# A change to a kernel

A Trainium2 kernel in Tile for eight cores. Each change is traced through the code before it is run; then its result is given, and at the end why.

## The inputs

From the reference program:

~~~python
kernel_name = 'mk_seq_preln_d1_jaxref_r4_11a00e'
~~~

The reference program's inputs, by name, type and shape, before any split over the cores:

~~~text
L0_attn_x: bfloat16 [2, 2048, 1024]
L0_attn_Wq_d: bfloat16 [1024, 12]
L0_attn_bq_d: bfloat16 [12]
L0_attn_W_qk: bfloat16 [12, 128]
L0_attn_b_qk: bfloat16 [128]
L0_attn_Wkv_d: bfloat16 [1024, 4]
L0_attn_bkv_d: bfloat16 [4]
L0_attn_Wv_u: bfloat16 [4, 1024]
L0_attn_bv_u: bfloat16 [1024]
L0_attn_Wo: bfloat16 [1024, 1024]
L0_attn_bo: bfloat16 [1024]
L0_ffn_lora_A: bfloat16 [8, 16, 1024]
L0_ffn_lora_B: bfloat16 [8, 1024, 16]
L0_ffn_W: bfloat16 [1024, 1024]
L0_ffn_bias: bfloat16 [1024]
L0_ffn_lora_weights: bfloat16 [8]
~~~

## The kernel

This version passes the check below.

~~~python
from contextlib import ExitStack
import numpy as np
import ml_dtypes
import concourse.bass as bass
from concourse import mybir
F32 = mybir.dt.float32
BF = mybir.dt.bfloat16
I16 = mybir.dt.int16
I32 = mybir.dt.int32
AF = mybir.ActivationFunctionType
OP = mybir.AluOpType
AX = mybir.AxisListType
ALPHA, GAMMA, FIT = 0.50390625, 0.25, 0.7535041
SAFE_SCORE = 70.0
ALL = [list(range(8))]
CORES = ("core_a", "core_b", "hbm")
bf = ml_dtypes.bfloat16
def input_shard_spec():
    return {
        "L0_attn_x": ("core_a", ("core_b", "hbm"), None),
        "L0_ffn_W": (None, CORES),
        "L0_ffn_lora_A": (None, None, CORES),
    }
def _constants():
    shift = round(-128.0 * np.log2(FIT) * 4) / 4
    c1 = np.zeros((128, 428), np.float32)
    c1[:, 0:128] = np.eye(128)
    selk = c1[0:5, 128:256]
    for j in range(4):
        for l in range(4):
            selk[1 + l, 32 * j + l] = 0.5 if j < 3 else 64.0
        selk[0, 32 * j + 4] = 1.0 if j < 3 else 184.0
    selk[0, 96 + 5] = 16256.0
    selk[0, 96 + 6] = 0.6640625
    selk[0, 96 + 7] = shift
    for l in range(4):
        c1[l, 256 + l] = 2.0
    c1[4, 260:288] = 1.0
    for g in range(1, 4):
        c1[0:13, 300 + 32 * g : 313 + 32 * g] = np.eye(13)
    c1 = c1.astype(bf)
    f = np.zeros((128, 5), np.float32)
    f[:, 0] = 1.0
    f[96:100, 0] = 1.0 / np.log(2.0)
    for h in range(4):
        f[32 * h : 32 * h + 32, 1 + h] = 1.0
    c1[:, 288:298] = f.view(np.uint16).view(bf)
    wqc = np.zeros((128, 8, 4, 32), np.float32)
    for g in range(1, 4):
        wqc[32 * g + 12, :, :, 5] = 1.0
        wqc[32 * g + 12, :, :, 7] = 1.0
    pair = np.tile(np.eye(64, dtype=np.float32) / 1024, (2, 2))
    return c1, wqc.reshape(128, 1024).astype(bf), pair
def kernel(tc, ins, outs):
    nc = tc.nc
    PE, ACT, DVE, POOL = nc.tensor, nc.scalar, nc.vector, nc.gpsimd
    c1_np, wqc_np, pair_np = _constants()
    c_1 = nc.inline_tensor(c1_np, name="c_1")
    c_wq = nc.inline_tensor(wqc_np, name="c_wq")
    c_pair = nc.inline_tensor(pair_np, name="c_pair")
    x_d = ins["L0_attn_x"].rearrange("a s d -> (a s) d")
    out_d = outs[0].rearrange("b s d -> (b s) d").rearrange("(c t p) (h f) -> t h p c f", c=8, t=8, p=64, h=2)
    with ExitStack() as es:
        cp = es.enter_context(tc.tile_pool(name="const", bufs=1))
        wk = es.enter_context(tc.tile_pool(name="work", bufs=2))
        ps = es.enter_context(tc.tile_pool(name="ps", bufs=1, space=bass.MemoryType.PSUM))
        es.enter_context(tc.manual_schedule())
        def bank(tag, dt=F32, n=1, bufs=1):
            w = 512 * n * (1 if dt == F32 else 2)
            return ps.tile([128, w], dt, tag=tag, bufs=bufs, name="ps" + tag)
        def psA(dt=F32):
            return bank("A", dt, 2, 2)
        def psD(dt=F32):
            return bank("D", dt, 1, 2)
        def psV(dt=F32):
            return bank("V", dt)
        def psE(dt=F32):
            return bank("E", dt)
        ACT.preload_act_table_set("natural_log_exp_and_others")
        bsel = nc.tensor.partition_id() // 4
        x_sb = [cp.tile([128, 1024], BF, name=f"x{t}") for t in range(4)]
        c1 = cp.tile([128, 428], BF, name="c1")
        ident = c1[:, 0:128]
        selk = c1[0:5, 128:256]
        selv = c1[0:32, 256:288]
        repl = c1[0:13, 300:428]
        qsc = c1[:, 288:290].bitcast(F32)
        maskb = c1[:, 290:298].bitcast(F32)
        wd = cp.tile([128, 8, 18], BF, name="wd")
        bd = cp.tile([128, 17], BF, name="bd")
        wqk = cp.tile([13, 128], BF, name="wqk")
        wq = cp.tile([128, 8, 4, 32], BF, name="wq")
        POOL.memset(wd[:, :, 12:13], 0.0)
        POOL.memset(wd[:, :, 17:18], 1.0 / 1024)
        POOL.memset(bd[:, 12:13], 1.0)
        nc.sync.dma_start(out=x_sb[0][:], in_=x_d[0:128, :])
        ACT.dma_start(out=c1[:], in_=c_1[:, :])
        ACT.dma_start(out=wd[:, :, 0:12], in_=ins["L0_attn_Wq_d"].rearrange("(p c) n -> p c n", p=128))
        ACT.dma_start(out=wd[:, :, 13:17], in_=ins["L0_attn_Wkv_d"].rearrange("(p c) n -> p c n", p=128))
        nc.sync.dma_start(out=x_sb[1][:], in_=x_d[128:256, :])
        nc.sync.dma_start(out=x_sb[2][:], in_=x_d[256:384, :])
        nc.sync.dma_start(out=x_sb[3][:], in_=x_d[384:512, :])
        nc.sync.dma_start(out=bd[:, 0:12], in_=ins["L0_attn_bq_d"][None, :].broadcast_to([128, 12]))
        nc.sync.dma_start(out=bd[:, 13:17], in_=ins["L0_attn_bkv_d"][None, :].broadcast_to([128, 4]))
        nc.sync.dma_start(out=wqk[0:12, :], in_=ins["L0_attn_W_qk"][:, :])
        nc.sync.dma_start(out=wqk[12:13, :], in_=ins["L0_attn_b_qk"][None, :])
        nc.sync.dma_start(out=wq[:].rearrange("k h j r -> k (h j r)"), in_=c_wq[:, :])
        eps = cp.tile([128, 1], F32, name="eps")
        POOL.memset(eps[:], 1e-5)
        onesd = cp.tile([128, 128], BF, name="onesd")
        POOL.memset(onesd[:], 1.0 / 1024)
        wdc = cp.tile([128, 8, 18], BF, name="wdc")
        POOL.memset(wdc[:, :, 17:18], 1.0 / 1024)
        cb = cp.tile([128, 4, 128], BF, name="cb")
        POOL.memset(cb[:], 0.0)
        ones = cp.tile([128, 128], BF, name="ones")
        POOL.memset(ones[:], 1.0)
        ss = cp.tile([128, 4], F32, name="ss")
        junk = cp.tile([128, 1024], BF, name="junk")
        xT = [wk.tile([128, 8, 128], BF, name="xT", tag="P", bufs=13) for t in range(4)]
        pm = psE()
        cps = psV()
        def down(t):
            for c in range(8):
                PE.matmul(cps[:, t * 32 : t * 32 + 18], xT[t][:, c, :], wdc[:, c, :], start=(c == 0), stop=(c == 7))
        for t in range(4):
            tr = (psD, psD, psA, psA)[t](BF)
            xv = x_sb[t][:].rearrange("p (k c) -> p c k", c=8)
            for c in range(8):
                PE.transpose(tr[:, c * 128 : (c + 1) * 128], xv[:, c, :], ident)
            if t == 0:
                for c in range(8):
                    PE.matmul(pm[:, 0:17], onesd[:], wd[:, c, 0:17], start=(c == 0), stop=(c == 7))
            ACT.activation(junk[:], x_sb[t][:], AF.Square, accum_out=ss[:, t : t + 1])
            DVE.tensor_copy(xT[t][:].rearrange("p c t -> p (c t)"), tr[:, 0:1024])
            if t == 0:
                DVE.tensor_tensor(wdc[:, :, 0:17], wd[:, :, 0:17],
                                  pm[:, None, 0:17].broadcast_to([128, 8, 17]), OP.subtract)
            if t == 2:
                PE.matmul(pm[:, 128:256], repl, wqk[:], start=True, stop=True, skip_group_check=True)
                for a in range(2):
                    DVE.tensor_copy(wq[:, a * 4 : a * 4 + 4, :, 0:4],
                                    pm[:, 128:256].rearrange("k (a j b l) -> k a b j l", a=2, j=4, b=4)[:, a])
            if t >= 1:
                down(t - 1)
        down(3)
        wsq = cp.tile([13, 128], BF, name="wsq")
        POOL.tensor_tensor(wsq[:], wqk[:], wqk[:], OP.mult)
        cv = cps[:, 0:128].rearrange("p (t n) -> p t n", t=4)
        mm = cp.tile([128, 4], F32, name="mm")
        mu = cp.tile([128, 4], F32, name="mu")
        var = cp.tile([128, 4], F32, name="var")
        r1 = cp.tile([128, 4], F32, name="r1")
        cf = cp.tile([128, 4, 17], F32, name="cf")
        DVE.tensor_copy(mu[:], cv[:, :, 17])
        DVE.tensor_tensor(mm[:], mu[:], mu[:], OP.mult)
        DVE.scalar_tensor_tensor(var[:], ss[:], 1.0 / 1024, mm[:], OP.mult, OP.subtract)
        ACT.activation(r1[:], var[:], AF.Ln, bias=eps[:])
        ACT.activation(r1[:], r1[:], AF.Exp, scale=-0.5)
        DVE.tensor_tensor(cf[:], cv[:, :, 0:17], r1[:, :, None].broadcast_to([128, 4, 17]), OP.mult)
        DVE.tensor_tensor(cb[:, :, 0:5], cf[:, :, 12:17], bd[:, None, 12:17].broadcast_to([128, 4, 5]), OP.add)
        DVE.tensor_tensor(cb[:, :, 32:128].rearrange("p t (g n) -> p t g n", g=3)[:, :, :, 0:13],
                          cf[:, :, None, 0:13].broadcast_to([128, 4, 3, 13]),
                          bd[:, None, None, 0:13].broadcast_to([128, 4, 3, 13]), OP.add)
        pq = psD(BF)
        for t in range(4):
            PE.transpose(pq[:, t * 128 : (t + 1) * 128], cb[:, t, :], ident)
        cq = cp.tile([128, 512], BF, name="cq")
        DVE.tensor_copy(cq[:], pq[:, 0:512])
        kall = cp.tile([5, 8, 512], BF, name="kall")
        with tc.collective(replica_groups=ALL, shared_outs=[kall[:]], sems=1) as cc:
            (recv,) = cc.sems
            cc.remote_dma_broadcast_einops(kall[:], cq[0:5, :], remote_sem=recv, repeat="R p f -> S p R f")
            cc.wait_inc(recv, 16, acquire=[kall[:]])
        qf = cp.tile([128, 8, 512], BF, name="qf")
        def q_mm(dsts):
            for hb in range(8):
                for g, (tt, dst) in enumerate(dsts):
                    r = slice(32 + 32 * g, 45 + 32 * g)
                    PE.matmul(dst[:, hb * 64 : (hb + 1) * 64], wq[r, hb, :, :].rearrange("k j r -> k (j r)"),
                              cq[r, tt * 64 : (tt + 1) * 64], start=(hb == 0), stop=(hb == 7), skip_group_check=True)
        qa, qb = psA(), psA()
        qd, qd2, qe, qv_ = psD(), psD(), psE(), psV()
        q_mm([(0, qa[:, 0:512]), (1, qa[:, 512:1024]), (4, qd)])
        ACT.activation(qf[:, 0:2, :].rearrange("p a f -> p (a f)"), qa[:], AF.Copy, scale=qsc)
        DVE.tensor_scalar(qf[:, 4, :], qd[:], qsc, None, OP.mult)
        sqc = cp.tile([128, 4, 45], F32, name="sqc")
        nr = cp.tile([128, 2, 4], F32, name="nr")
        nrm = cp.tile([128, 2], BF, name="nrm")
        DVE.tensor_tensor(sqc[:], cb[:, :, 0:45], cb[:, :, 0:45], OP.mult)
        DVE.tensor_reduce(nr[:, 0, :], sqc[:, :, 32:45], AX.X, OP.add)
        DVE.tensor_reduce(nr[:, 1, :], sqc[:, :, 1:5], AX.X, OP.add)
        DVE.tensor_reduce(nrm[:], nr[:], AX.X, OP.max)
        q_mm([(2, qb[:, 0:512]), (3, qb[:, 512:1024]), (5, qd2)])
        PE.matmul(qe[0:1, 0:128], ones[0:13, 0:1], wsq[:], start=True, stop=True)
        for s in range(2):
            PE.matmul(qe[0:1, 128 + s * 128 : 256 + s * 128], nrm[:, s : s + 1], ident, start=True, stop=True)
        ACT.activation(qf[:, 2:4, :].rearrange("p a f -> p (a f)"), qb[:], AF.Copy, scale=qsc)
        sm = cp.tile([1, 8], F32, name="sm")
        wn = cp.tile([1, 32], F32, name="wn")
        DVE.tensor_reduce(sm[:, 0:2], qe[0:1, 128:384].rearrange("p (s f) -> p s f", s=2), AX.X, OP.max)
        kn = cp.tile([1, 2], BF, name="kn")
        DVE.tensor_copy(kn[:], sm[:, 1:2].broadcast_to([1, 2]))
        knall = cp.tile([1, 8, 2], BF, name="knall")
        with tc.collective(replica_groups=ALL, shared_outs=[knall[:]], sems=1) as cc:
            (recv2,) = cc.sems
            cc.remote_dma_broadcast_einops(knall[:], kn[:], remote_sem=recv2, repeat="R p f -> S p R f")
            cc.wait_inc(recv2, 16, acquire=[knall[:]])
        DVE.tensor_reduce(wn[:], qe[0:1, 0:128].rearrange("p (h l) -> p h l", l=4), AX.X, OP.add)
        DVE.tensor_reduce(sm[:, 2:3], wn[:], AX.X, OP.max)
        DVE.tensor_tensor(sm[:, 3:4], sm[:, 2:3], sm[:, 0:1], OP.mult)
        DVE.tensor_scalar(qf[:, 5, :], qd2[:], qsc, None, OP.mult)
        kf = cp.tile([128, 2048], BF, name="kf")
        ka, kb = psA(), psA()
        for g in range(4):
            dst = (ka, kb)[g // 2][:, (g % 2) * 512 : (g % 2) * 512 + 512]
            PE.matmul(dst, selk, kall[:, bass.ds(bsel * 4 + g, 1), :], start=True, stop=True)
            if g % 2 == 0:
                ACT.copy(kf[:, g * 512 : (g + 1) * 512], dst)
            else:
                DVE.tensor_copy(kf[:, g * 512 : (g + 1) * 512], dst)
        qe2 = psE()
        q_mm([(6, qe2), (7, qv_)])
        DVE.tensor_scalar(qf[:, 6, :], qe2[:], qsc, None, OP.mult)
        ACT.activation(qf[:, 7, :], qv_[:], AF.Copy, scale=qsc)
        flag = cp.tile([1, 1], I32, name="flag")
        DVE.tensor_reduce(sm[:, 4:5], knall[:].rearrange("p r f -> p (r f)"), AX.X, OP.max)
        DVE.tensor_scalar(flag[:], sm[:, 4:5], sm[:, 3:4], 4.0 * SAFE_SCORE * SAFE_SCORE, OP.mult, OP.is_gt)
        need = nc.values_load(flag[:], min_val=0, max_val=1)
        with tc.If(need):
            qall = qf[:].rearrange("p a f -> p (a f)")
            with tc.For_i(0, 64) as i:
                qs = wk.tile([128, 64], BF, name="qs")
                DVE.tensor_copy(qs[:], qall[:, bass.ds(i * 64, 64)])
                mx = wk.tile([64, 4, 4], F32, name="mx")
                for j in range(4):
                    rows = slice(32 * j, 32 * j + 4)
                    for g in range(2):
                        pa = psA()
                        for s in range(2):
                            PE.matmul(pa[0:64, s * 512 : (s + 1) * 512], qs[rows, :],
                                      kf[rows, (2 * g + s) * 512 : (2 * g + s + 1) * 512], start=True, stop=True)
                        DVE.tensor_reduce(mx[:, j, g : g + 1], pa[0:64, :], AX.X, OP.max)
                    DVE.tensor_tensor(mx[:, j, 2:3], mx[:, j, 0:1], mx[:, j, 1:2], OP.max)
                z4 = wk.tile([64, 128], BF, name="z4")
                DVE.memset(z4[:], 0.0)
                DVE.tensor_scalar(z4[:, 4:128:32], mx[:, :, 2], -1.0, None, OP.mult)
                DVE.tensor_scalar(z4[:, 100:101], mx[:, 3, 2:3], -np.log(2.0) / 128, None, OP.mult)
                DVE.tensor_copy(z4[:, 102:103], z4[:, 100:101])
                pd = psD()
                PE.matmul(pd[:, 0:64], z4[:], ident[0:64, 0:64], start=True, stop=True)
                DVE.tensor_tensor(qall[:, bass.ds(i * 64, 64)], qs[:], pd[:, 0:64], OP.add)
        v_act = cp.tile([128, 16, 32], BF, name="v_act")
        v_al = cp.tile([128, 16, 32], BF, name="v_al")
        v_ga = cp.tile([128, 16, 32], BF, name="v_ga")
        def v_feat():
            pv = psE()
            for c in range(16):
                PE.matmul(pv[:, c * 32 : (c + 1) * 32], kf[0:32, c * 128 : (c + 1) * 128], selv,
                          start=(c == 0), stop=(c == 15), skip_group_check=True)
            DVE.tensor_copy(v_act[:].rearrange("p c l -> p (c l)"), pv[:])
            DVE.tensor_scalar(v_al[:], v_act[:], ALPHA, None, OP.mult)
            DVE.tensor_scalar(v_ga[:], v_act[:], GAMMA, None, OP.mult)
        w_sb = cp.tile([128, 8, 128], BF, name="w_sb")
        a_sb = cp.tile([128, 128], BF, name="a_sb")
        coefb = cp.tile([128, 1], BF, name="coefb")
        b_sb = cp.tile([128, 8, 128], BF, name="b_sb")
        wo_sb = cp.tile([128, 8, 1024], BF, name="wo_sb")
        wv_sb = cp.tile([4, 1024], BF, name="wv_sb")
        bv_sb = cp.tile([128, 8], BF, name="bv_sb")
        bo_sb = cp.tile([1, 1024], BF, name="bo_sb")
        fb = cp.tile([128, 512], BF, name="fb")
        x2 = cp.tile([128, 8, 512], BF, name="x2")
        pair = cp.tile([128, 128], F32, name="pair")
        POOL.tensor_copy(w_sb[0:1, 0, 0:1], knall[0:1, 0, 0:1])
        nc.sync.dma_start(out=w_sb[:], in_=ins["L0_ffn_W"].rearrange("(c p) d -> p c d", p=128))
        nc.sync.dma_start(out=a_sb[:], in_=ins["L0_ffn_lora_A"].rearrange("n r d -> (n r) d"))
        nc.sync.dma_start(out=coefb[:], in_=ins["L0_ffn_lora_weights"][:, None].broadcast_to([8, 16]))
        nc.sync.dma_start(out=b_sb[:], in_=ins["L0_ffn_lora_B"].rearrange("n (p c) r -> p n (c r)", p=128))
        nc.sync.dma_start(out=wv_sb[:], in_=ins["L0_attn_Wv_u"][:, :])
        nc.sync.dma_start(out=wo_sb[:], in_=ins["L0_attn_Wo"].rearrange("(c p) d -> p c d", p=128))
        nc.sync.dma_start(out=bv_sb[:], in_=ins["L0_attn_bv_u"].rearrange("(c p) -> p c", p=128))
        nc.sync.dma_start(out=bo_sb[:], in_=ins["L0_attn_bo"][None, :])
        nc.sync.dma_start(out=pair[:], in_=c_pair[:, :])
        nc.sync.dma_start(out=fb[:], in_=ins["L0_ffn_bias"].rearrange("(h f) -> h f", h=2)[:, None, :].broadcast_to([2, 64, 512]))
        x_h = x_d.rearrange("(t p) (h f) -> h p t f", p=64, h=2)
        for h in range(2):
            nc.sync.dma_start(out=x2[h * 64 : h * 64 + 64], in_=x_h[h])
        bt = cp.tile([128, 1024], BF, name="bt")
        a_s = cp.tile([128, 128], BF, name="a_s")
        wsh = cp.tile([128, 1024], BF, name="wsh")
        weff = cp.tile([128, 8, 1024], BF, name="weff")
        wcomb = cp.tile([128, 1024], BF, name="wcomb")
        brow = cp.tile([1, 1024], BF, name="brow")
        hold = {}
        def w_bt():
            coef = cp.tile([128, 1], F32, name="coef")
            POOL.tensor_scalar(coef[:], coefb[:], 2.0, None, OP.mult)
            POOL.tensor_scalar(a_s[:], a_sb[:], coef[:], None, OP.mult)
            p = psE(BF)
            for c in range(8):
                PE.transpose(p[:, c * 128 : (c + 1) * 128], b2[:, c, :, :].rearrange("p n r -> p (n r)"), ident)
            DVE.tensor_copy(bt[:].rearrange("k (p c) -> k c p", c=8), p[:].rearrange("k (c p) -> k c p", c=8))
        def w_eff(h):
            p = psE()
            for q in range(4):
                PE.matmul(p[:, q * 128 : (q + 1) * 128], w_sb[:, h * 4 + q, :], ident, start=(q == 0), stop=False,
                          skip_group_check=True)
            PE.matmul(p[:], a_s[:], bt[:, h * 512 : (h + 1) * 512], start=False, stop=True, skip_group_check=True)
            DVE.tensor_copy(wsh[:, h * 512 : (h + 1) * 512], p[:])
        def w_gather():
            with tc.collective(replica_groups=ALL, shared_outs=[weff[:]], sems=1) as cc:
                (recv,) = cc.sems
                cc.remote_dma_broadcast_einops(weff[:], wsh[:], remote_sem=recv, repeat="R p f -> S p R f")
                cc.wait_inc(recv, 16, acquire=[weff[:]])
        def w_vb():
            p = psE(BF)
            for c in range(8):
                PE.transpose(p[:, c * 4 : c * 4 + 4], wv_sb[:, c * 128 : (c + 1) * 128], ident[0:4, 0:4])
            wvt = cp.tile([128, 8, 4], BF, name="wvt")
            DVE.tensor_copy(wvt[:], p[:, 0:32].rearrange("p (c l) -> p c l", c=8))
            for a in range(2):
                w4 = wvb[:, 528 * a : 528 * a + 640].rearrange("p (j s) -> p j s", s=160)
                for h in range(4):
                    POOL.tensor_scalar(w4[:, :, h * 4 : h * 4 + 4], wvt[:, a * 4 : a * 4 + 4, :], maskb[:, h : h + 1],
                                       None, OP.mult)
        def w_comb(h, q):
            if q == 0:
                hold["p"] = psE()
            p = hold["p"]
            for c in range(q * 2, q * 2 + 2):
                PE.matmul(p[:], wvb[:, c * 128 : (c + 1) * 128], wo_sb[:, c, h * 512 : (h + 1) * 512],
                          start=(c == 0), stop=(c == 7))
            if q == 3:
                DVE.tensor_copy(wcomb[:, h * 512 : (h + 1) * 512], p[:])
        def w_brow(h, q):
            if q == 0:
                hold["p"] = psE()
            p = hold["p"]
            for c in range(q * 2, q * 2 + 2):
                PE.matmul(p[0:1, :], bv_sb[:, c : c + 1], wo_sb[:, c, h * 512 : (h + 1) * 512],
                          start=(c == 0), stop=(c == 7))
            if q == 3:
                DVE.tensor_tensor(brow[:, h * 512 : (h + 1) * 512], p[0:1, :], bo_sb[:, h * 512 : (h + 1) * 512], OP.add)
        b2 = cp.tile([128, 8, 8, 16], BF, name="b2")
        wvb = cp.tile([128, 1168], BF, name="wvb")
        def w_pre():
            POOL.memset(wvb[:], 0.0)
            POOL.tensor_copy(b2[:].rearrange("p c n r -> p n c r"), b_sb[:].rearrange("p n (c r) -> p n c r", c=8))
        bg = [None, v_feat] + [None] * 8 + [w_pre] + [None] * 3 + [w_bt] + [None] * 3 + [lambda: w_eff(0), None, None]
        bg += [lambda: w_eff(1), None, None, w_gather, w_vb, None, None, None]
        for f in (w_comb, w_brow):
            for h in range(2):
                for q in range(4):
                    bg.append(lambda f=f, h=h, q=q: f(h, q))
                bg += [None, None]
        def epilogue(t, ctxT):
            x1 = wk.tile([128, 512], BF, name="x1")
            x1c = wk.tile([128, 512], BF, name="x1c")
            xb = wk.tile([128, 512], BF, name="xb")
            x1T = wk.tile([128, 4, 128], BF, name="x1T")
            st = wk.tile([128, 4], F32, name="st")
            osb = wk.tile([128, 512], BF, name="osb")
            gj = wk.tile([128, 128], F32, name="gj")
            def e3():
                p = psE()
                for h in range(2):
                    PE.matmul(p[h * 64 : h * 64 + 64, :], ctxT[:], wcomb[:, h * 512 : (h + 1) * 512],
                              start=True, stop=False, skip_group_check=True)
                for h in range(2):
                    PE.matmul(p[h * 64 : h * 64 + 64, :], ones[0:1, 0:64], brow[:, h * 512 : (h + 1) * 512],
                              start=False, stop=True, skip_group_check=True)
                DVE.scalar_tensor_tensor(x1[:], p[:], 1.0, x2[:, t, :], OP.mult, OP.add, accum_out=st[:, 0:1])
                POOL.tensor_tensor(xb[:], x1[:], fb[:], OP.add)
            def e4():
                p = psE()
                PE.matmul(p[:, 0:1], pair[:], st[:, 0:1], start=True, stop=True)
                DVE.tensor_scalar(x1c[:], x1[:], p[:, 0:1], None, OP.subtract)
            def e4b():
                p = psE(BF)
                for c in range(4):
                    PE.transpose(p[:, c * 128 : (c + 1) * 128], x1c[:, c * 128 : (c + 1) * 128], ident)
                DVE.tensor_copy(x1T[:].rearrange("p c t -> p (c t)"), p[:, 0:512])
            def e5():
                p = psE()
                for c in range(4):
                    PE.matmul(p[:, 0:128], x1T[:, c, :], x1T[:, c, :], start=(c == 0), stop=(c == 3))
                DVE.tensor_tensor_reduce(gj[:], p[:, 0:128], ident, 1.0, 0.0, OP.mult, OP.add, st[:, 1:2])
            def e6():
                p = psE()
                PE.matmul(p[:, 0:1], pair[:], st[:, 1:2], start=True, stop=True)
                ACT.activation(st[:, 2:3], p[:, 0:1], AF.Ln, bias=eps[:])
                ACT.activation(st[:, 3:4], st[:, 2:3], AF.Exp, scale=-0.5)
            def e7(q):
                if q == 0:
                    hold["f"] = psE()
                p = hold["f"]
                for c in range(q * 2, q * 2 + 2):
                    for h in range(2):
                        PE.matmul(p[h * 64 : h * 64 + 64, :], x1T[:, c % 4, (c // 4) * 64 : (c // 4) * 64 + 64],
                                  weff[:, c, h * 512 : (h + 1) * 512], start=(c == 0), stop=(c == 7),
                                  skip_group_check=True)
                if q == 3:
                    DVE.scalar_tensor_tensor(osb[:], p[:], st[:, 3:4], xb[:], OP.mult, OP.add)
            def e8():
                ev = wk.tile([128, 8, 512], BF, name="ev", bufs=3)
                with tc.collective(replica_groups=ALL, shared_outs=[ev[:]], sems=1) as cc:
                    (recv,) = cc.sems
                    cc.remote_dma_broadcast_einops(ev[:], osb[:], remote_sem=recv, repeat="R p f -> S p R f")
                    cc.wait_inc(recv, 16, acquire=[ev[:]])
                for h in range(2):
                    nc.sync.dma_start(out=out_d[t, h], in_=ev[h * 64 : h * 64 + 64])
            return [None, None, e3, None, e4, None, e4b, None, e5, None, e6] + [
                lambda q=q: e7(q) for q in range(4)] + [None, e8]
        LAG = 9
        T = 8
        Ps, Ds, V = {}, {}, {}
        cur = {}
        def scores(m):
            tt, s = m // 24, m % 24
            A = psA()
            units = [((2 * s + u) // 3, (2 * s + u) % 3) for u in range(2)]
            for u, (kc, j) in enumerate(units):
                PE.matmul(A[:, u * 512 : (u + 1) * 512], kf[32 * j : 32 * j + 32, kc * 128 : (kc + 1) * 128],
                          qf[32 * j : 32 * j + 32, tt, :], start=True, stop=True)
            for kc in range(16):
                if dstep(tt, kc) == s:
                    D = psD()
                    PE.matmul(D[:], kf[96:128, kc * 128 : (kc + 1) * 128], qf[96:128, tt, :], start=True, stop=True)
                    if kc % 2 == 0:
                        cur["u"] = wk.tile([128, 2, 512], I16, name="u", tag="u", bufs=3)
                    DVE.tensor_scalar(cur["u"][:, kc % 2, :], D[:], 0.0, None, OP.max)
                    if kc % 2 == 1:
                        expd(tt, kc // 2)
            P = wk.tile([128, 1024], BF, name="P", tag="P", bufs=13)
            ACT.activation(P[:], A[:], AF.Exp)
            Ps[m] = (P, units)
        def dstep(tt, kc):
            return kc * 3 // 2 if tt < T - 1 else kc * 5 // 4
        def expd(tt, q):
            u = cur["u"][:].rearrange("p k f -> p (k f)")
            z = wk.tile([128, 1024], I16, name="z", tag="z", bufs=3)
            e = wk.tile([128, 1024], I16, name="e", tag="e", bufs=6)
            d = wk.tile([128, 1024], BF, name="d", tag="d", bufs=6)
            DVE.tensor_scalar(z[:], u, 127, 0x3F80, OP.bitwise_and, OP.bitwise_or)
            DVE.tensor_scalar(e[:], u, -128, None, OP.bitwise_and)
            POOL.tensor_tensor(d[:], u.bitcast(BF), z[:].bitcast(BF), OP.mult)
            Ds[tt, q] = (e, d)
        def av(m):
            tt, s = m // 24, m % 24
            if s == 0:
                V[tt] = psV()
            v = V[tt]
            q = s // 3
            e, d = Ds[tt, q]
            work = []
            for h, x, w in ((0, e, v_al), (0, d, v_ga), (1, e, v_al), (1, d, v_ga)):
                work.append((3, w[:, 2 * q + h, :], x[:].bitcast(BF)[:, h * 512 : (h + 1) * 512]))
            dv = ([], work[0:2], work[2:4])[s % 3]
            P, units = Ps.pop(m)
            mm = dv[0:1] + [(j, v_act[:, kc, :], P[:, u * 512 : (u + 1) * 512]) for u, (kc, j) in enumerate(units)]
            for j, w, x in mm + dv[1:]:
                PE.matmul(v[32 * j : 32 * j + 32, :], w, x, start=(tt, j) not in cur, stop=False, skip_group_check=True)
                cur[tt, j] = 1
        def finish(tt):
            ctxT = wk.tile([128, 64], BF, name="ctxT")
            vt = wk.tile([128, 16, 32], F32, name="vt")
            rec = wk.tile([128, 16], F32, name="rec")
            ctx = wk.tile([128, 2, 8, 4], BF, name="ctx")
            DVE.transpose(vt[:].rearrange("p c l -> p (c l)"), V[tt][:])
            DVE.reciprocal(rec[:], vt[:, :, 4])
            DVE.tensor_tensor(ctx[:].rearrange("p t h l -> p h t l"),
                              vt[:].rearrange("p (h t) l -> p h t l", t=2)[:, :, :, 0:4],
                              rec[:].rearrange("p (h t) -> p h t", t=2)[:, :, :, None].broadcast_to([128, 8, 2, 4]),
                              OP.mult)
            DVE.transpose(ctxT[:], ctx[:].rearrange("p t h l -> p (t h l)"))
            return ctxT
        N = 24 * T
        queue = []
        for m in range(N + 40):
            if m < N:
                scores(m)
                queue.append((m, m + LAG + (2 if m % 24 == 0 and m else 0) - max(0, (m - N + 24) // 4)))
            busy = False
            if bg and m >= 1:
                f = bg.pop(0)
                if f:
                    f()
                    busy = True
            done = 0
            while queue and (queue[0][1] <= m or m >= N) and done < (1 if busy else 2):
                k, _ = queue.pop(0)
                av(k)
                done += 1
                if k % 24 == 23:
                    tt = k // 24
                    bg += epilogue(tt, finish(tt))
                    break
            if m >= N and not queue:
                break
        for f in bg:
            if f:
                f()
~~~

## The check

Each version is built for the chip and then run in the instruction-level simulator with its race detector on. The run must end, and the outputs must be finite and agree with the reference within bounds. A version can fail by a data race, a semaphore race, a deadlock, NaN or inf, wrong values, a read of memory that it has not written, or a refusal by the build. The simulator fills memory that was never written with NaN and refuses most reads of bytes that still belong to an earlier tile. Tile gives a tile its slot at its first write; tiles of one tag take their slots in the order in which the code first writes them, while other ready work may be reordered; a deadlock over slots is found when the kernel is built.

## Change 1, to the kernel above

~~~diff
--- before.py
+++ after.py
@@ -50,11 +50,12 @@
         wqc[32 * g + 12, :, :, 5] = 1.0
         wqc[32 * g + 12, :, :, 7] = 1.0
     pair = np.tile(np.eye(64, dtype=np.float32) / 1024, (2, 2))
-    return c1, wqc.reshape(128, 1024).astype(bf), pair
+    return c1[:, 0:128].copy(), c1[:, 128:].copy(), wqc.reshape(128, 1024).astype(bf), pair
 def kernel(tc, ins, outs):
     nc = tc.nc
     PE, ACT, DVE, POOL = nc.tensor, nc.scalar, nc.vector, nc.gpsimd
-    c1_np, wqc_np, pair_np = _constants()
+    c0_np, c1_np, wqc_np, pair_np = _constants()
+    c_0 = nc.inline_tensor(c0_np, name="c_0")
     c_1 = nc.inline_tensor(c1_np, name="c_1")
     c_wq = nc.inline_tensor(wqc_np, name="c_wq")
     c_pair = nc.inline_tensor(pair_np, name="c_pair")
@@ -79,13 +80,14 @@
         ACT.preload_act_table_set("natural_log_exp_and_others")
         bsel = nc.tensor.partition_id() // 4
         x_sb = [cp.tile([128, 1024], BF, name=f"x{t}") for t in range(4)]
-        c1 = cp.tile([128, 428], BF, name="c1")
-        ident = c1[:, 0:128]
-        selk = c1[0:5, 128:256]
-        selv = c1[0:32, 256:288]
-        repl = c1[0:13, 300:428]
-        qsc = c1[:, 288:290].bitcast(F32)
-        maskb = c1[:, 290:298].bitcast(F32)
+        ident_t = cp.tile([128, 128], BF, name="ident")
+        ident = ident_t[:]
+        c1 = cp.tile([128, 300], BF, name="c1")
+        selk = c1[0:5, 0:128]
+        selv = c1[0:32, 128:160]
+        repl = c1[0:13, 172:300]
+        qsc = c1[:, 160:162].bitcast(F32)
+        maskb = c1[:, 162:170].bitcast(F32)
         wd = cp.tile([128, 8, 18], BF, name="wd")
         bd = cp.tile([128, 17], BF, name="bd")
         wqk = cp.tile([13, 128], BF, name="wqk")
@@ -93,13 +95,14 @@
         POOL.memset(wd[:, :, 12:13], 0.0)
         POOL.memset(wd[:, :, 17:18], 1.0 / 1024)
         POOL.memset(bd[:, 12:13], 1.0)
-        nc.sync.dma_start(out=x_sb[0][:], in_=x_d[0:128, :])
-        ACT.dma_start(out=c1[:], in_=c_1[:, :])
-        ACT.dma_start(out=wd[:, :, 0:12], in_=ins["L0_attn_Wq_d"].rearrange("(p c) n -> p c n", p=128))
+        nc.sync.dma_start(out=ident_t[:], in_=c_0[:, :])
+        ACT.dma_start(out=x_sb[0][:], in_=x_d[0:128, :])
+        nc.sync.dma_start(out=wd[:, :, 0:12], in_=ins["L0_attn_Wq_d"].rearrange("(p c) n -> p c n", p=128))
         ACT.dma_start(out=wd[:, :, 13:17], in_=ins["L0_attn_Wkv_d"].rearrange("(p c) n -> p c n", p=128))
         nc.sync.dma_start(out=x_sb[1][:], in_=x_d[128:256, :])
         nc.sync.dma_start(out=x_sb[2][:], in_=x_d[256:384, :])
         nc.sync.dma_start(out=x_sb[3][:], in_=x_d[384:512, :])
+        nc.sync.dma_start(out=c1[:], in_=c_1[:, :])
         nc.sync.dma_start(out=bd[:, 0:12], in_=ins["L0_attn_bq_d"][None, :].broadcast_to([128, 12]))
         nc.sync.dma_start(out=bd[:, 13:17], in_=ins["L0_attn_bkv_d"][None, :].broadcast_to([128, 4]))
         nc.sync.dma_start(out=wqk[0:12, :], in_=ins["L0_attn_W_qk"][:, :])
@@ -136,16 +139,17 @@
             if t == 0:
                 DVE.tensor_tensor(wdc[:, :, 0:17], wd[:, :, 0:17],
                                   pm[:, None, 0:17].broadcast_to([128, 8, 17]), OP.subtract)
-            if t == 2:
-                PE.matmul(pm[:, 128:256], repl, wqk[:], start=True, stop=True, skip_group_check=True)
-                for a in range(2):
-                    DVE.tensor_copy(wq[:, a * 4 : a * 4 + 4, :, 0:4],
-                                    pm[:, 128:256].rearrange("k (a j b l) -> k a b j l", a=2, j=4, b=4)[:, a])
-            if t >= 1:
-                down(t - 1)
+            if t >= 2:
+                down(t - 2)
+        down(2)
         down(3)
+        pw = psE()
+        PE.matmul(pw[:, 0:128], repl, wqk[:], start=True, stop=True)
         wsq = cp.tile([13, 128], BF, name="wsq")
         POOL.tensor_tensor(wsq[:], wqk[:], wqk[:], OP.mult)
+        for a in range(2):
+            ACT.copy(wq[:, a * 4 : a * 4 + 4, :, 0:4],
+                     pw[:, 0:128].rearrange("k (a j b l) -> k a b j l", a=2, j=4, b=4)[:, a])
         cv = cps[:, 0:128].rearrange("p (t n) -> p t n", t=4)
         mm = cp.tile([128, 4], F32, name="mm")
         mu = cp.tile([128, 4], F32, name="mu")
@@ -182,8 +186,9 @@
         qa, qb = psA(), psA()
         qd, qd2, qe, qv_ = psD(), psD(), psE(), psV()
         q_mm([(0, qa[:, 0:512]), (1, qa[:, 512:1024]), (4, qd)])
+        q_mm([(2, qb[:, 0:512]), (3, qb[:, 512:1024]), (5, qd2)])
         ACT.activation(qf[:, 0:2, :].rearrange("p a f -> p (a f)"), qa[:], AF.Copy, scale=qsc)
-        DVE.tensor_scalar(qf[:, 4, :], qd[:], qsc, None, OP.mult)
+        ACT.activation(qf[:, 2:4, :].rearrange("p a f -> p (a f)"), qb[:], AF.Copy, scale=qsc)
         sqc = cp.tile([128, 4, 45], F32, name="sqc")
         nr = cp.tile([128, 2, 4], F32, name="nr")
         nrm = cp.tile([128, 2], BF, name="nrm")
@@ -191,13 +196,12 @@
         DVE.tensor_reduce(nr[:, 0, :], sqc[:, :, 32:45], AX.X, OP.add)
         DVE.tensor_reduce(nr[:, 1, :], sqc[:, :, 1:5], AX.X, OP.add)
         DVE.tensor_reduce(nrm[:], nr[:], AX.X, OP.max)
-        q_mm([(2, qb[:, 0:512]), (3, qb[:, 512:1024]), (5, qd2)])
         PE.matmul(qe[0:1, 0:128], ones[0:13, 0:1], wsq[:], start=True, stop=True)
         for s in range(2):
             PE.matmul(qe[0:1, 128 + s * 128 : 256 + s * 128], nrm[:, s : s + 1], ident, start=True, stop=True)
-        ACT.activation(qf[:, 2:4, :].rearrange("p a f -> p (a f)"), qb[:], AF.Copy, scale=qsc)
         sm = cp.tile([1, 8], F32, name="sm")
         wn = cp.tile([1, 32], F32, name="wn")
+        DVE.tensor_scalar(qf[:, 4, :], qd[:], qsc, None, OP.mult)
         DVE.tensor_reduce(sm[:, 0:2], qe[0:1, 128:384].rearrange("p (s f) -> p s f", s=2), AX.X, OP.max)
         kn = cp.tile([1, 2], BF, name="kn")
         DVE.tensor_copy(kn[:], sm[:, 1:2].broadcast_to([1, 2]))
@@ -206,26 +210,26 @@
             (recv2,) = cc.sems
             cc.remote_dma_broadcast_einops(knall[:], kn[:], remote_sem=recv2, repeat="R p f -> S p R f")
             cc.wait_inc(recv2, 16, acquire=[knall[:]])
+        kf = cp.tile([128, 2048], BF, name="kf")
+        ka, kb = psA(), psA()
+        for g in range(4):
+            PE.matmul((ka, kb)[g // 2][:, (g % 2) * 512 : (g % 2) * 512 + 512], selk,
+                      kall[:, bass.ds(bsel * 4 + g, 1), :], start=True, stop=True)
+        qe2 = psD()
+        q_mm([(6, qe2), (7, qv_)])
+        ACT.copy(kf[:, 0:512], ka[:, 0:512])
+        DVE.tensor_copy(kf[:, 512:1024], ka[:, 512:1024])
+        ACT.copy(kf[:, 1024:1536], kb[:, 0:512])
+        DVE.tensor_copy(kf[:, 1536:2048], kb[:, 512:1024])
         DVE.tensor_reduce(wn[:], qe[0:1, 0:128].rearrange("p (h l) -> p h l", l=4), AX.X, OP.add)
         DVE.tensor_reduce(sm[:, 2:3], wn[:], AX.X, OP.max)
         DVE.tensor_tensor(sm[:, 3:4], sm[:, 2:3], sm[:, 0:1], OP.mult)
-        DVE.tensor_scalar(qf[:, 5, :], qd2[:], qsc, None, OP.mult)
-        kf = cp.tile([128, 2048], BF, name="kf")
-        ka, kb = psA(), psA()
-        for g in range(4):
-            dst = (ka, kb)[g // 2][:, (g % 2) * 512 : (g % 2) * 512 + 512]
-            PE.matmul(dst, selk, kall[:, bass.ds(bsel * 4 + g, 1), :], start=True, stop=True)
-            if g % 2 == 0:
-                ACT.copy(kf[:, g * 512 : (g + 1) * 512], dst)
-            else:
-                DVE.tensor_copy(kf[:, g * 512 : (g + 1) * 512], dst)
-        qe2 = psE()
-        q_mm([(6, qe2), (7, qv_)])
-        DVE.tensor_scalar(qf[:, 6, :], qe2[:], qsc, None, OP.mult)
-        ACT.activation(qf[:, 7, :], qv_[:], AF.Copy, scale=qsc)
         flag = cp.tile([1, 1], I32, name="flag")
         DVE.tensor_reduce(sm[:, 4:5], knall[:].rearrange("p r f -> p (r f)"), AX.X, OP.max)
         DVE.tensor_scalar(flag[:], sm[:, 4:5], sm[:, 3:4], 4.0 * SAFE_SCORE * SAFE_SCORE, OP.mult, OP.is_gt)
+        ACT.activation(qf[:, 7, :], qv_[:], AF.Copy, scale=qsc)
+        ACT.activation(qf[:, 6, :], qe2[:], AF.Copy, scale=qsc)
+        DVE.tensor_scalar(qf[:, 5, :], qd2[:], qsc, None, OP.mult)
         need = nc.values_load(flag[:], min_val=0, max_val=1)
         with tc.If(need):
             qall = qf[:].rearrange("p a f -> p (a f)")
@@ -291,8 +295,11 @@
         wsh = cp.tile([128, 1024], BF, name="wsh")
         weff = cp.tile([128, 8, 1024], BF, name="weff")
         wcomb = cp.tile([128, 1024], BF, name="wcomb")
-        brow = cp.tile([1, 1024], BF, name="brow")
-        hold = {}
+        browp = cp.tile([128, 2, 512], BF, name="browp")
+        bb = cp.tile([128, 512], BF, name="bb")
+        bvp = cp.tile([128, 8, 32], BF, name="bvp")
+        sel4 = cp.tile([128, 64], BF, name="sel4")
+        keep = {}
         def w_bt():
             coef = cp.tile([128, 1], F32, name="coef")
             POOL.tensor_scalar(coef[:], coefb[:], 2.0, None, OP.mult)
@@ -326,34 +333,47 @@
                                        None, OP.mult)
         def w_comb(h, q):
             if q == 0:
-                hold["p"] = psE()
-            p = hold["p"]
+                keep["p"] = psE()
+            p = keep["p"]
             for c in range(q * 2, q * 2 + 2):
                 PE.matmul(p[:], wvb[:, c * 128 : (c + 1) * 128], wo_sb[:, c, h * 512 : (h + 1) * 512],
                           start=(c == 0), stop=(c == 7))
             if q == 3:
                 DVE.tensor_copy(wcomb[:, h * 512 : (h + 1) * 512], p[:])
-        def w_brow(h, q):
-            if q == 0:
-                hold["p"] = psE()
-            p = hold["p"]
-            for c in range(q * 2, q * 2 + 2):
-                PE.matmul(p[0:1, :], bv_sb[:, c : c + 1], wo_sb[:, c, h * 512 : (h + 1) * 512],
-                          start=(c == 0), stop=(c == 7))
-            if q == 3:
-                DVE.tensor_tensor(brow[:, h * 512 : (h + 1) * 512], p[0:1, :], bo_sb[:, h * 512 : (h + 1) * 512], OP.add)
+        def w_brow(h):
+            sl = slice(h * 512, (h + 1) * 512)
+            p = psE()
+            for k in range(2):
+                for g in range(4):
+                    c = 4 * k + g
+                    PE.matmul(p[32 * g : 32 * g + 32, :], bvp[:, c, :], wo_sb[:, c, sl], start=(k == 0),
+                              stop=(k == 1 and g > 0), skip_group_check=True)
+            PE.matmul(p[0:32, :], ident[0:1, 0:32], bo_sb[:, sl], start=False, stop=True, skip_group_check=True)
+            DVE.tensor_copy(browp[:, h, :], p[:])
+        def w_bb():
+            p = psE()
+            for h in range(2):
+                PE.matmul(p[h * 64 : h * 64 + 64, :], sel4[:], browp[:, h, :], start=True, stop=True,
+                          skip_group_check=True)
+            DVE.tensor_copy(bb[:], p[:])
+        def w_x2(t):
+            POOL.tensor_tensor(x2[:, t, :], x2[:, t, :], bb[:], OP.add)
         b2 = cp.tile([128, 8, 8, 16], BF, name="b2")
         wvb = cp.tile([128, 1168], BF, name="wvb")
         def w_pre():
             POOL.memset(wvb[:], 0.0)
+            POOL.memset(bvp[:], 0.0)
+            POOL.tensor_copy(bvp[:, :, 0], bv_sb[:])
+            POOL.memset(sel4[:], 0.0)
+            for g in range(4):
+                POOL.memset(sel4[32 * g : 32 * g + 1, :], 1.0)
             POOL.tensor_copy(b2[:].rearrange("p c n r -> p n c r"), b_sb[:].rearrange("p n (c r) -> p n c r", c=8))
-        bg = [None, v_feat] + [None] * 8 + [w_pre] + [None] * 3 + [w_bt] + [None] * 3 + [lambda: w_eff(0), None, None]
-        bg += [lambda: w_eff(1), None, None, w_gather, w_vb, None, None, None]
-        for f in (w_comb, w_brow):
-            for h in range(2):
-                for q in range(4):
-                    bg.append(lambda f=f, h=h, q=q: f(h, q))
-                bg += [None, None]
+        Z = (0, None)
+        bg = [Z, (400, v_feat)] + [Z] * 6 + [(0, w_pre)] + [Z] * 3 + [(600, w_bt), Z, Z]
+        bg += [(650, lambda: w_eff(0)), Z, (650, lambda: w_eff(1)), Z, (0, w_gather), (300, w_vb), Z, Z]
+        for h in range(2):
+            bg += [(635, lambda h=h, q=q: w_comb(h, q)) for q in range(4)] + [Z]
+        bg += [(900, lambda: w_brow(0)), Z, (900, lambda: w_brow(1)), Z, (372, w_bb), Z, (0, lambda: w_x2(0))]
         def epilogue(t, ctxT):
             x1 = wk.tile([128, 512], BF, name="x1")
             x1c = wk.tile([128, 512], BF, name="x1c")
@@ -361,31 +381,26 @@
             x1T = wk.tile([128, 4, 128], BF, name="x1T")
             st = wk.tile([128, 4], F32, name="st")
             osb = wk.tile([128, 512], BF, name="osb")
-            gj = wk.tile([128, 128], F32, name="gj")
+            gj = wk.tile([128, 512], BF, name="gj")
             def e3():
                 p = psE()
                 for h in range(2):
                     PE.matmul(p[h * 64 : h * 64 + 64, :], ctxT[:], wcomb[:, h * 512 : (h + 1) * 512],
                               start=True, stop=False, skip_group_check=True)
-                for h in range(2):
-                    PE.matmul(p[h * 64 : h * 64 + 64, :], ones[0:1, 0:64], brow[:, h * 512 : (h + 1) * 512],
-                              start=False, stop=True, skip_group_check=True)
                 DVE.scalar_tensor_tensor(x1[:], p[:], 1.0, x2[:, t, :], OP.mult, OP.add, accum_out=st[:, 0:1])
                 POOL.tensor_tensor(xb[:], x1[:], fb[:], OP.add)
             def e4():
                 p = psE()
                 PE.matmul(p[:, 0:1], pair[:], st[:, 0:1], start=True, stop=True)
                 DVE.tensor_scalar(x1c[:], x1[:], p[:, 0:1], None, OP.subtract)
+                DVE.tensor_tensor_reduce(gj[:], x1c[:], x1c[:], 1.0, 0.0, OP.mult, OP.add, st[:, 1:2])
+                if t < 7:
+                    w_x2(t + 1)
             def e4b():
                 p = psE(BF)
                 for c in range(4):
                     PE.transpose(p[:, c * 128 : (c + 1) * 128], x1c[:, c * 128 : (c + 1) * 128], ident)
                 DVE.tensor_copy(x1T[:].rearrange("p c t -> p (c t)"), p[:, 0:512])
-            def e5():
-                p = psE()
-                for c in range(4):
-                    PE.matmul(p[:, 0:128], x1T[:, c, :], x1T[:, c, :], start=(c == 0), stop=(c == 3))
-                DVE.tensor_tensor_reduce(gj[:], p[:, 0:128], ident, 1.0, 0.0, OP.mult, OP.add, st[:, 1:2])
             def e6():
                 p = psE()
                 PE.matmul(p[:, 0:1], pair[:], st[:, 1:2], start=True, stop=True)
@@ -393,8 +408,8 @@
                 ACT.activation(st[:, 3:4], st[:, 2:3], AF.Exp, scale=-0.5)
             def e7(q):
                 if q == 0:
-                    hold["f"] = psE()
-                p = hold["f"]
+                    keep["f"] = psE()
+                p = keep["f"]
                 for c in range(q * 2, q * 2 + 2):
                     for h in range(2):
                         PE.matmul(p[h * 64 : h * 64 + 64, :], x1T[:, c % 4, (c // 4) * 64 : (c // 4) * 64 + 64],
@@ -410,9 +425,8 @@
                     cc.wait_inc(recv, 16, acquire=[ev[:]])
                 for h in range(2):
                     nc.sync.dma_start(out=out_d[t, h], in_=ev[h * 64 : h * 64 + 64])
-            return [None, None, e3, None, e4, None, e4b, None, e5, None, e6] + [
-                lambda q=q: e7(q) for q in range(4)] + [None, e8]
-        LAG = 9
+            return [Z, Z, (372, e3), Z, (200, e4), Z, (400, e4b), (200, e6), Z] + [
+                (635, lambda q=q: e7(q)) for q in range(4)] + [Z, (0, e8)]
         T = 8
         Ps, Ds, V = {}, {}, {}
         cur = {}
@@ -434,7 +448,8 @@
                         expd(tt, kc // 2)
             P = wk.tile([128, 1024], BF, name="P", tag="P", bufs=13)
             ACT.activation(P[:], A[:], AF.Exp)
-            Ps[m] = (P, units)
+            for u, (kc, j) in enumerate(units):
+                Ps[tt, kc, j] = P[:, u * 512 : (u + 1) * 512]
         def dstep(tt, kc):
             return kc * 3 // 2 if tt < T - 1 else kc * 5 // 4
         def expd(tt, q):
@@ -446,22 +461,17 @@
             DVE.tensor_scalar(e[:], u, -128, None, OP.bitwise_and)
             POOL.tensor_tensor(d[:], u.bitcast(BF), z[:].bitcast(BF), OP.mult)
             Ds[tt, q] = (e, d)
-        def av(m):
-            tt, s = m // 24, m % 24
-            if s == 0:
+        def av(tt, kc):
+            if kc == 0:
                 V[tt] = psV()
             v = V[tt]
-            q = s // 3
-            e, d = Ds[tt, q]
-            work = []
-            for h, x, w in ((0, e, v_al), (0, d, v_ga), (1, e, v_al), (1, d, v_ga)):
-                work.append((3, w[:, 2 * q + h, :], x[:].bitcast(BF)[:, h * 512 : (h + 1) * 512]))
-            dv = ([], work[0:2], work[2:4])[s % 3]
-            P, units = Ps.pop(m)
-            mm = dv[0:1] + [(j, v_act[:, kc, :], P[:, u * 512 : (u + 1) * 512]) for u, (kc, j) in enumerate(units)]
-            for j, w, x in mm + dv[1:]:
-                PE.matmul(v[32 * j : 32 * j + 32, :], w, x, start=(tt, j) not in cur, stop=False, skip_group_check=True)
-                cur[tt, j] = 1
+            e, d = Ds[tt, kc // 2]
+            half = slice((kc % 2) * 512, (kc % 2) * 512 + 512)
+            mm = [(3, v_al, e[:].bitcast(BF)[:, half])] + [(j, v_act, Ps[tt, kc, j]) for j in range(3)]
+            mm += [(3, v_ga, d[:, half])]
+            for i, (j, w, x) in enumerate(mm):
+                PE.matmul(v[32 * j : 32 * j + 32, :], w[:, kc, :], x, start=(kc == 0 and i < 4), stop=(kc == 15 and i > 0),
+                          skip_group_check=True)
         def finish(tt):
             ctxT = wk.tile([128, 64], BF, name="ctxT")
             vt = wk.tile([128, 16, 32], F32, name="vt")
@@ -477,27 +487,31 @@
             return ctxT
         N = 24 * T
         queue = []
-        for m in range(N + 40):
+        for tt in range(T):
+            for kc in range(16):
+                p = (3 * kc + 2) // 2 + 2
+                d = dstep(tt, kc | 1) + 6 + (kc % 2)
+                hold = 2 if tt and kc < 2 else 0
+                queue.append((tt, kc, 24 * tt + max(p, d) + hold))
+        credit = 0
+        m = 0
+        while m < N or queue or bg:
             if m < N:
                 scores(m)
-                queue.append((m, m + LAG + (2 if m % 24 == 0 and m else 0) - max(0, (m - N + 24) // 4)))
-            busy = False
-            if bg and m >= 1:
-                f = bg.pop(0)
+            credit = min(max(credit, -400) + 532, 850)
+            while queue and (queue[0][2] <= m or m >= N):
+                tt, kc, _ = queue.pop(0)
+                av(tt, kc)
+                credit -= 635
+                if kc == 15:
+                    bg += epilogue(tt, finish(tt))
+                if m < N:
+                    break
+            while bg and (bg[0][0] <= credit + 330 + 60 * max(0, len(bg) - 4) or m >= N):
+                cost, f = bg.pop(0)
+                credit -= cost
                 if f:
                     f()
-                    busy = True
-            done = 0
-            while queue and (queue[0][1] <= m or m >= N) and done < (1 if busy else 2):
-                k, _ = queue.pop(0)
-                av(k)
-                done += 1
-                if k % 24 == 23:
-                    tt = k // 24
-                    bg += epilogue(tt, finish(tt))
+                elif m < N:
                     break
-            if m >= N and not queue:
-                break
-        for f in bg:
-            if f:
-                f()
+            m += 1
~~~

### Trace

1. Hunks in order.
 - Constants: `_constants` returns four arrays, and `c1` splits into `ident` [128,128] and `c1` [128,300].
 - Input DMAs are reordered over sync and ACT.
 - `down` lags by two, and the `repl` matmul moves to a new E tile `pw` with ACT copies into `wq`.
 - The second `q_mm` moves up, `qe2` moves from tag E to D, and the evacuations of `qf` and `kf` are reordered.
 - `brow` becomes `browp`, `bb`, `bvp` and `sel4`; `x2` is updated in place.
 - `e5` is replaced by a reduce in `e4`, and `gj` becomes bf16 [128,512].
 - `av` works per (tt, kc), with a credit scheduler. `hold` the dict becomes `keep`.

2. Constant offsets. Old columns minus 128: selk 128→0, selv 256→128, qsc 288→160, maskb 290→162, repl 300→172. The slices match, and 172..300 ends the tile. Column 160 is byte 320, a multiple of 4, so the F32 bitcast is aligned. Four returned values meet four names.

3. `down` and `pw`. For t=2 `down(0)`, t=3 `down(1)`, then 2 and 3: each tile once, at columns 32t. A later `start` clears bits in the bank but not data, as the Trainium skill's PSUM page states, and each group is finished by then. E has one slot: `pw` needs `pm` released, whose last reader is the t=0 subtract. `pw` is read by two ACT copies before `qe` is first written. `wq` slices [128,4,4,4] match `k b j l`. ACT may read PSUM, and the output is SBUF.

4. Tags A and D around the queries. D's first writes are tr0, tr1, pq, qd, qd2, qe2. qe2 takes qd's slot, so does PE wait on something behind it? The reader of qd is `DVE.tensor_scalar(qf[:, 4, :], qd[:], ...)`, placed after the `nrm` reduces and before the read of `qe`; its inputs come from earlier PE work. ka and kb wait for the ACT reads of qa and qb, which need only earlier matmuls. No cycle. Within each `q_mm` call the row groups write different banks. ACT and DVE read different banks of ka and of kb. All `qf` slices are written before `values_load`.

5. Bias path. For half h, `bvp[:, c, :]` has bv in column 0 and zeros elsewhere, from the memset. Quadrant g receives c=g with start, then c=4+g. The `ident[0:1, 0:32]` matmul adds bo to row 0 of quadrant 0. All 128 rows are written, rows other than 0, 32, 64, 96 being zero. `sel4` has ones in those four rows, so each half of `bb` is the sum in every row, matching the (h p) layout of `x2`. The K=1 matmul shares row group 0 with the K=128 ones, so it is not on a disjoint row tile. bf16 rounding of `x2 + bb` is of the size of the rounding that `x1` gets anyway.

6. Who updates `x2` before `e3` reads it? `w_x2(0)` is the last entry of the first `bg`, ahead of any epilogue; `w_x2(t + 1)` runs in `e4` of t, ahead of e3 of t+1. `bg` is first in, first out. Each slice is updated once.

7. Variance. `e4` sums x1c squared over 512 columns per partition into F32 `st[:, 1:2]`, and `pair` adds p and p+64. The Gram diagonal gave the same quantity. Both inputs are in SBUF and start at partition 0. A bf16 `gj` beside an F32 accumulator has the same form as `x1` with `accum_out`. `e6` follows in the list.

8. `e3` without the brow matmuls: two halves each `start=True`, no stop. The skill's PSUM page says the last flag has no observable effect, and the group check is skipped.

9. `av` operands. mm has i=0 for j=3, i=1..3 for j=0..2, i=4 again j=3. Start at kc=0 holds for i<4, once per quadrant, so v_ga accumulates. Weights `w[:, kc, :]` and halves by kc%2 agree with how `expd` packs kc pairs.

10. Are the keys present, and do slots suffice? For tt<7, d gives kc0 at 7, kc1 8, kc2 10, kc15 29; kc15's last P is at s=23 and its expd at 22. For tt>0 the hold makes kc0 9, kc1 10, kc2 11, kc3 12, kc4 13. P of s=0 is used last at 9 and s=1 at 10, while their 13-slot reuse comes at 13 and 14. Later lags are 8 or 7. The tag e has six slots: q6 is written at 19, and q0 was freed at 10. For tt=7, due is max(p,d), kc13 runs at 23, and kc14 and kc15 drain at m=192. V of tt starts at relative step 9; `finish` of tt-1 is emitted at 5.

11. `ctxT` has two slots, so, to be safe, `e3(t)` must precede `finish(t+2)`. Could the credit starve `bg`? By hand: v_feat runs at m=1 (first av m=7), w_pre at 7, w_bt 10, w_eff at 12 and 13, gather 14, w_comb from 16 to 30, w_brow 31 and 32, w_bb 33, `w_x2(0)` 34. `e3(0)` costs 372: at m=36, len 13 gives -503+330+540=367, refused; at m=39 credit is 132 and it runs. `finish(2)` is at m=77. The length term grows with backlog, so later epilogues drain. At m≥192 everything drains and the loop ends.

12. E across steps: w_comb and e7 hold one E tile over four entries, and only idle entries or none lie between, so no other `psE` intrudes.

13. SBUF bytes per partition. const: about 107,216. work: P 26,624, u and z 12,288, e and d 24,576, ev 24,576, the rest 17,952: 106,016. That is 213,232, above about 212,800, so does it overflow? `x_sb[2]` is named `x2`, like the later `x2`; the four `x_sb` tiles must be distinct under bufs=1, so names act as tags and these two share a slot. That removes 2,048: 211,184. Padding to 32 bytes adds about 368: 211,552, leaving about 1.2 KiB.

14. POOL additions: memsets at partitions 0, 32, 64, 96, SBUF only; `bv_sb` is loaded by a DMA traced before. No PSUM operand reaches POOL.

15. No fault was found. The riskiest new accesses are the `ctxT` reuse, closed by the growing term `60 * max(0, len(bg) - 4)`, and the SBUF total, which fits narrowly on the sum of step 13. The forecast is that the version passes.

Verdict before the run: it passes the check (chance of passing: 80 in 100).

### Result

The version passed the check.

## Why change 1 passed

A near version deadlocked:

~~~text
concourse.bass_interp.DeadlockException: Deadlock detected!
Tile ctxT_1596 (needed by I-1603, InstStreamTranspose from kernel.py::486) is waiting for a slot of tag 'ctxT' (without tag= or offset=, a tile's tag is its name) of pool 'work' (bufs=2); all of that tag's slots are held by ctxT_1266, ctxT_936.
Tile psD_1653 (needed by I-1654, InstMatmult from kernel.py::443) is waiting for a slot of tag 'D' of pool 'ps' (bufs=2); all of that tag's slots are held by psD_1614, psD_1623.
If the tiles on a line above must be live at the same time, raise bufs= for their tag or give some of them another tag.
[cut]
~~~

From that version to this one:

~~~diff
--- before.py
+++ after.py
@@ -499,5 +499,5 @@
             if m < N:
                 scores(m)
-            credit = min(credit + 532, 850)
+            credit = min(max(credit, -400) + 532, 850)
             while queue and (queue[0][2] <= m or m >= N):
                 tt, kc, _ = queue.pop(0)
@@ -508,5 +508,5 @@
                 if m < N:
                     break
-            while bg and (bg[0][0] <= credit + 330 or m >= N):
+            while bg and (bg[0][0] <= credit + 330 + 60 * max(0, len(bg) - 4) or m >= N):
                 cost, f = bg.pop(0)
                 credit -= cost
~~~

The tightest place is tag `ctxT` of pool `work` (bufs=2). `e3(t)` is the last reader of `ctxT` of tile t, so emitting it before `finish(t+2)` is the safe order; emitted later, it can be stuck on PE behind work that waits for DVE reads after `finish(t+2)`. `finish(2)` falls at m=77 (24·2+29).

Near version, by hand: up to m=76 the income is 77·532=40964 and 47 `av` calls cost 29845, leaving 11119. The cap `850` has discarded 3006 by m=7, so at most 8113 remains. The entries ahead of `e3(0)` cost 9852 and `e3(0)` needs credit of at least 42, 9894 in all. It is therefore emitted after `finish(2)`, whose final `DVE.transpose` is I-1603. That fits the message: ctxT_1596 waits while ctxT_1266 and ctxT_936 (likely tiles 1 and 0) hold both slots. psD_1653 likely waits because its predecessors' DVE reads sit behind I-1603.

In this version `max(credit, -400)` forgives debt and `60 * max(0, len(bg) - 4)` relaxes the test. A recount puts `e3(0)` at m=39, 38 steps before `finish(2)`. Both terms matter later too: an epilogue costs 3712, while a tile leaves 24·532−16·635=2608.

The deciding rule, that a slot is freed only after its readers, comes from the message and the code. The build deadlock gave no program for a chip.

The trace in hindsight. The forecast was right. Step 11 decided it, with a safe condition, "`e3(t)` must precede `finish(t+2)`", and the right m=77.

Its hand run recounts exactly: w_comb from 16 to 30, w_brow at 31 and 32, w_bb at 33, `w_x2(0)` at 34, the refusal at 367 at m=36 and `e3(0)` at m=39. Step 10's "Later lags are 8 or 7" is false: for tiles 1 to 6 the lag is 6 at s=8 and at every third step after it, which only frees those slots earlier.

"so later epilogues drain" was a guess; the pass settles it in the simulator. Step 15 credits only the length term and omits the floor `max(credit, -400)`. Step 13's 107,216, 106,016 and 211,184 recount exactly, and the pass settles that narrow fit.

To carry over. When a cost-credit scheduler decides when a tile's last reader is emitted, compare total income with total cost up to the step that needs the slot again, counting credit lost to the cap and debt forgiven by a floor.
